# A change to a kernel

A Trainium2 kernel in Tile. Each change is traced through the code before it is run; then its result is given, and at the end why.

## The inputs

From the reference program:

~~~python
kernel_name = 'mk_xattn_ffn_d2_seqx_r8_1f17cd'
~~~

The reference program's inputs, by name, type and shape:

~~~text
x: float32 [8, 128, 512]
ctx_4096: float32 [8, 128, 512]
mask_1x1xSxS2_ff0: float32 [1, 1, 128, 128]
L0_xattn_Wq: float32 [512, 512]
L0_xattn_bq: float32 [512]
L0_xattn_Wk: float32 [512, 512]
L0_xattn_bk: float32 [512]
L0_ffn_W: float32 [512, 512]
L0_ffn_b: float32 [512]
L0_ffn_A: float32 [64, 512]
L0_ffn_B: float32 [512, 64]
L0_ffn_gate_w: float32 [4, 512]
L0_ffn_gate_b: float32 [4]
L1_xattn_q_proj_w: float32 [4096, 512]
L1_xattn_k_proj_w: float32 [1024, 512]
L1_xattn_v_proj_w: float32 [1024, 512]
L1_xattn_o_proj_w: float32 [512, 4096]
L1_xattn_q_norm_w: float32 [128]
L1_xattn_k_norm_w: float32 [128]
L1_ffn_gate_w: int32 [512, 1792]
L1_ffn_gate_z: int32 [4, 1792]
L1_ffn_gate_s: float32 [4, 1792]
L1_ffn_up_w: int32 [512, 1792]
L1_ffn_up_z: int32 [4, 1792]
L1_ffn_up_s: float32 [4, 1792]
L1_ffn_down_w: int32 [1792, 512]
L1_ffn_down_z: int32 [14, 512]
L1_ffn_down_s: float32 [14, 512]
~~~

## The kernel

This version passes the check below. Parts that the changes do not touch are left out, as marked.

~~~python
import math
from contextlib import ExitStack, nullcontext
import concourse.bass as bass
import concourse.tile as tile
from concourse import mybir
from concourse.masks import make_identity
from concourse._compat import with_exitstack
F32 = mybir.dt.float32
F32R = mybir.dt.float32r
I32 = mybir.dt.int32
AF = mybir.ActivationFunctionType
ALU = mybir.AluOpType
AX = mybir.AxisListType
PSUM = bass.MemoryType.PSUM
P = 128
D = 512
KT = D // P
NB = 8
HB = 4
TOK = HB * P
NG = 8
NREP = 4
HD = 128
SQ = 32
NQ = P // SQ
IC = 1792
NI = IC // P
LN_EPS = 1e-5
RMS_EPS = 1e-5
def f32(ap):
    return ap.bitcast(F32)
@with_exitstack
def tile_layers(ctx: ExitStack, tc: tile.TileContext, t, out: bass.AP):
    nc = tc.nc
    def pool(stack, name, bufs, space=None, side="left"):
        kw = {"side": side}
        if space is not None:
            kw["space"] = space
        return stack.enter_context(tc.tile_pool(name=name, bufs=bufs, reuse_waits="tile", **kw))
# ... lines 40 to 43 left out
    dram = ctx.enter_context(tc.tile_pool(name="dram", bufs=1, space=bass.MemoryType.DRAM))
    ident = const.tile([P, P], F32, name="ident")
    make_identity(nc, ident)
    nhalf = const.tile([P, 16], F32, name="nhalf")
    nc.vector.memset(nhalf, -0.5)
    def split_pool(h, lo, src):
        nc.gpsimd.tensor_scalar(h, src, 1.0, 1.0, ALU.mult, ALU.mult)
        nc.gpsimd.tensor_tensor(lo, src, f32(h), ALU.subtract)
    def split_fast(h, lo, src):
        nc.scalar.copy(h, src)
        nc.vector.tensor_tensor(lo, src, f32(h), ALU.subtract)
    def split_both(h, lo, src):
        nc.scalar.copy(h, src)
        nc.gpsimd.tensor_tensor(lo, src, f32(h), ALU.subtract)
    def load_split(dram_ap, h, lo, split, n=D):
        s = stage.tile([P, D], F32, name="wstage")
        nc.sync.dma_start(s[:, :n], dram_ap)
        split(h, lo, s[:, :n])
    def mm3(o, ah, al, bh, bl, start, stop):
        nc.tensor.matmul(o, ah, bl, start=start, stop=False)
        nc.tensor.matmul(o, ah, bh, start=False, stop=False)
        nc.tensor.matmul(o, al, bh, start=False, stop=stop)
    def layernorm_stats(x, keep=None):
        st = small.tile([P, 6], F32, name="bnst")
        nc.vector.bn_stats(st, x)
        mv, rstd = keep or (small.tile([P, 2], F32, name="mv"), small.tile([P, 1], F32, name="rstd"))
        nc.vector.bn_aggr(mv, st)
        nc.gpsimd.tensor_scalar(rstd, mv[:, 1:2], 1.0, LN_EPS, ALU.mult, ALU.add)
        nc.gpsimd.tensor_tensor(rstd, rstd, nhalf[:, 0:1], ALU.pow)
        return mv, rstd
    def layernorm_x(x, stats=None):
        mv, rstd = stats or layernorm_stats(x)
        xn = stage.tile([P, D], F32, name="xn", bufs=2)
        nc.vector.tensor_scalar(xn, x, mv[:, 0:1], rstd, ALU.subtract, ALU.mult)
        return xn
    def layernorm_t(xn, nh, nl, cols, ps_tr, extra=None):
        tp = ps_tr.tile([P, KT, P], F32, name="tr")
        for k in range(KT):
            nc.tensor.transpose(tp[:, k, :], xn[:, k * P : (k + 1) * P], ident)
        if nh is not None:
            layernorm_cut(tp, nh, nl, cols, extra)
        return tp
    def layernorm_cut(tp, nh, nl, cols, extra=None):
        nc.scalar.copy(nh[:, :, cols], tp)
        nc.vector.tensor_tensor(nl[:, :, cols], tp, f32(nh[:, :, cols]), ALU.subtract)
        if extra is not None:
            nc.scalar.copy(extra[:, :, cols], tp)
    def layernorm_T(hf, ps_tr, extra=None, keep=None):
        nh = big.tile([P, KT, TOK], F32R, name="xnT_h")
        nl = big.tile([P, KT, TOK], F32R, name="xnT_l")
        for b in range(HB):
            st = keep and layernorm_stats(xs[hf][:, b, :], keep(b))
            layernorm_t(layernorm_x(xs[hf][:, b, :], st), nh, nl, slice(b * P, (b + 1) * P), ps_tr, extra)
        return nh, nl
    xs = [const.tile([P, HB, D], F32, name=f"xs{hf}") for hf in range(2)]
    NE = 5
    skv = ctx.enter_context(ExitStack())
    cpool = pool(skv, "cpool", 1, side="right")
    kvp = pool(skv, "kvp", 2, side="right")
# ... lines 103 to 105 left out
    cTh = [cpool.tile([P, KT, TOK], F32R, name=f"cT_h{hf}") for hf in range(2)]
    cTl = [cpool.tile([P, KT, TOK], F32R, name=f"cT_l{hf}") for hf in range(2)]
# ... lines 108 to 113 left out
    def tile_w0(nm):
        wts[nm] = tuple(
            w0.tile([P, KT, D], F32R, name=("wkf0_" if nm == "WkT" else "wq0_") + p) for p in "hl"
        )
    tile_w0("WqT")
    tile_w0("WkT")
    mvk = w0.tile([P, NB, 2], F32, name="mvk")
    rsk = w0.tile([P, NB], F32, name="rsk")
    vcol = w0.tile([P, KT], F32, name="vcol")
    ucol = w0.tile([P, KT], F32, name="ucol")
    usum = w0.tile([P, 1], F32, name="usum")
    trow = w0.tile([P, NB], F32, name="trow")
    def load_w0(nm, split):
        h, lo = wts[nm]
        for k in range(KT):
            load_split(t[nm][k * P : (k + 1) * P, :], h[:, k, :], lo[:, k, :], split)
    b0 = w0.tile([P, D], F32, name="b0")
    gb = w0.tile([P, 4], F32, name="gb")
    ag = w0.tile([P, KT, 68], F32, name="ag")
    bTh, bTl = (w0.tile([P, D], F32R, name=f"bT_{p}") for p in "hl")
    scale0 = 1.0 / math.sqrt(D)
    def proj_T(w, src, bias, dst, then=None):
        for j in range(KT):
            ps = ps_mm.tile([P, TOK], F32, name="mm")
            cols = slice(j * P, (j + 1) * P)
            for k in range(KT):
                mm3(
                    ps, w[0][:, k, cols], w[1][:, k, cols], src[0][:, k, :], src[1][:, k, :],
                    k == 0, k == KT - 1,
                )
            nc.scalar.activation(dst[:, j, :], ps, AF.Identity, bias=bias[:, j : j + 1])
            if then is not None:
                then(j)
    def dot(junk, a, b, o):
        nc.vector.scalar_tensor_tensor(junk, a, 1.0, b, ALU.mult, ALU.mult, accum_out=o)
    def layer0(hf):
# ... lines 150 to 152 left out
        for b in range(hf * HB, (hf + 1) * HB):
            w = stage.tile([P, D], F32, name="wstage")
            dot(w, xt[:, b - hf * HB, :], u_bc, trow[:, b : b + 1])
        tm = small.tile([P, HB], F32, name="tm")
# ... lines 157 to 159 left out
        sp = ps_s.tile([P, HB, P], F32, name="s")
# ... lines 161 to 166 left out
        nm = small.tile([P, HB], F32, name="nm")
        nc.vector.tensor_reduce(nm, sp, AX.X, ALU.max, negate=True)
        nms = l0.tile([P, HB], F32, name="nms")
# ... lines 170 to 172 left out
        pr = l0.tile([P, HB, P], F32, name="p0")
        sm = small.tile([P, HB], F32, name="sm")
# ... lines 175 to 179 left out
        rs = small.tile([P, HB], F32, name="rs")
        nc.vector.reciprocal(rs, sm)
        yield
        tp = ps_tr.tile([P, HB, P], F32, name="tr")
        for b in range(HB):
            nc.tensor.transpose(tp[:, b, :], pr[:, b, :], ident)
        pTh = l0.tile([P, HB, P], F32R, name="p0T")
        pTl = l0.tile([P, HB, P], F32, name="p0").bitcast(F32R)
        nc.scalar.copy(pTh, tp)
        nc.vector.tensor_tensor(pTl, tp, f32(pTh), ALU.subtract)
        for b in range(HB):
            ch, cl = (l0.tile([P, D], F32R, name=f"cn_{p}", bufs=1) for p in "hl")
            load_split(t["ctx"][hf * HB + b], ch, cl, split_pool)
            ps = ps_mm.tile([P, D], F32, name="mm")
# ... lines 194 to 198 left out
        xf = l0.tile([P, KT, TOK], F32, name="qx", bufs=2)
# ... lines 200 to 203 left out
        agp = ps_s.tile([P, HB, P], F32, name="s")
# ... lines 205 to 210 left out
        gs = l0.tile([P, HB, 4], F32, name="gs")
# ... lines 212 to 214 left out
        gm = l0.tile([P, HB], F32, name="gm")
        nc.vector.tensor_reduce(gm, gs, AX.X, ALU.max)
        ge = l0.tile([P, HB, 4], F32, name="ge")
        nc.vector.tensor_tensor(ge, gs, gm.unsqueeze(2).to_broadcast([P, HB, 4]), ALU.subtract)
        nc.scalar.activation(ge, ge, AF.Exp)
        gsum = l0.tile([P, HB], F32, name="gsum")
# ... lines 221 to 223 left out
        top = l0.tile([P, HB], F32, name="top")
        nc.vector.tensor_reduce(top, ge, AX.X, ALU.max)
        rtop = l0.tile([P, HB], F32, name="rtop")
        nc.vector.reciprocal(rtop, top)
        fac = l0.tile([P, HB, 4], F32, name="fac")
        nc.vector.tensor_tensor(fac[:, :, 0], top, rtop, ALU.mult)
        hi = l0.tile([P, HB, 4], F32, name="ghi")
        lo_ = l0.tile([P, HB, 4], F32, name="glo")
# ... lines 232 to 241 left out
        hm = l0.tile([P, HB, P], F32, name="p0")
# ... lines 243 to 252 left out
        tp = ps_tr.tile([P, HB, P], F32, name="tr")
        for b in range(HB):
            nc.tensor.transpose(tp[:, b, :], hm[:, b, :], ident)
        hmT = l0.tile([P, HB, P], F32R, name="p0T")
        nc.scalar.copy(hmT, tp)
        wh, wl = wts["WT"]
        for b in range(HB):
            cols = slice(b * P, (b + 1) * P)
            ps = ps_mm.tile([P, D], F32, name="mm")
# ... lines 262 to 266 left out
    def rms_factor(ssq, n, kind):
        ms = small.tile([P, 4], F32, name="ms" + kind)
        nc.gpsimd.tensor_scalar(ms[:, :n], ssq, 1.0 / HD, RMS_EPS, ALU.mult, ALU.add)
        r = small.tile([P, 4], F32, name="rr" + kind)
        nc.gpsimd.tensor_tensor(r[:, :n], ms[:, :n], nhalf[:, :n], ALU.pow)
        return r
    wqn = const.tile([P, HD], F32, name="wqn")
    wkn = const.tile([P, HD], F32, name="wkn")
    kT_d, v_d = {}, {}
    for g in range(NG):
        for hf in range(2):
            kT_d[g, hf] = dram.tile([P, NQ, HB * SQ], F32, name=f"kT_d{g}_{hf}")
            v_d[g, hf] = dram.tile([2, P, HB * HD], F32, name=f"v_d{g}_{hf}")
    kvw, kvo = {}, {}
    def kv_load(g):
        wst = kvw[g] = kvp.tile([P, KT, 2 * HD], F32, name="wkv", bufs=1)
        nc.sync.dma_start(wst, t["kvT"][g].rearrange("(k p) n -> p k n", p=P))
    def kv_cut(g):
        wst = kvw[g]
        wh, wl = kvw[g] = tuple(kvp.tile([P, KT, 2 * HD], F32R, name=f"wkv_{p}") for p in "hl")
        for k in range(KT):
            split_fast(wh[:, k, :], wl[:, k, :], wst[:, k, :])
    def kv_part(g, hf, b0_, ps=None):
        wh, wl = kvw[g]
        if b0_ == 0:
            kvo[g, hf] = (
                kvp.tile([P, HB, HD], F32, name="kn", bufs=1),
                kvp.tile([P, HB, HD], F32R, name="vh"),
                kvp.tile([P, HB, HD], F32R, name="vl"),
            )
        kn, vh, vl = kvo[g, hf]
        if ps is None:
            ps = ps_kv.tile([P, 2, 2 * HD], F32, name="kv")
            for i in range(2):
                cols = slice((b0_ + i) * P, (b0_ + i + 1) * P)
                for k in range(KT):
                    mm3(
                        ps[:, i, :], cTh[hf][:, k, cols], cTl[hf][:, k, cols], wh[:, k, :], wl[:, k, :],
                        k == 0, k == KT - 1,
                    )
            both = [(slice(b0_, b0_ + 2), ps)]
            ps = [ps[:, i, :] for i in range(2)]
        else:
            both = [(slice(b0_ + i, b0_ + i + 1), ps[i].unsqueeze(1)) for i in range(2)]
        ssq = small.tile([P, 2], F32, name="kssq")
        for i in range(2):
            junk = small.tile([P, HD], F32, name="junk", bufs=2)
            nc.scalar.activation(junk, ps[i][:, 0:HD], AF.Square, accum_out=ssq[:, i : i + 1])
        for bs, pp in both:
            nc.scalar.copy(vh[:, bs, :], pp[:, :, HD:])
            nc.vector.tensor_tensor(vl[:, bs, :], pp[:, :, HD:], f32(vh[:, bs, :]), ALU.subtract)
        rk = rms_factor(ssq, 2, "k")
        for i in range(2):
            nc.vector.scalar_tensor_tensor(
                kn[:, b0_ + i, :], ps[i][:, 0:HD], rk[:, i : i + 1], wkn, ALU.mult, ALU.mult
            )
    def kv_out(g, hf):
        kn, vh, vl = kvo.pop((g, hf))
        nc.sync.dma_start(v_d[g, hf][0], f32(vh).rearrange("p b d -> p (b d)"))
        nc.sync.dma_start(v_d[g, hf][1], f32(vl).rearrange("p b d -> p (b d)"))
        kb = kvp.tile([P, NQ, HB, SQ], F32, name="kT", bufs=1)
        nc.vector.transpose(
            kb.rearrange("p j b a -> p b j a"), kn.rearrange("p b (j c) -> p b j c", c=SQ)
        )
        nc.sync.dma_start(kT_d[g, hf], kb.rearrange("p j b a -> p j (b a)"))
    def kv_group(g):
        kv_load(g)
        kv_cut(g)
        for hf in range(2):
            for b0_ in (0, 2):
                kv_part(g, hf, b0_)
            kv_out(g, hf)
    c_st = [l0.tile([P, KT, TOK], F32, name="k0T", bufs=2) for _ in range(2)]
    wk_st, wq_st = (l0.tile([P, KT, D], F32, name="qx", bufs=2) for _ in range(2))
    bq_bc, bk_bc = (l0.tile([P, D], F32R, name=f"cn_{p}", bufs=1).bitcast(F32) for p in "hl")
    wkT_st = big.tile([P, KT, D], F32, name="xnT_h")
    wqT_st = big.tile([P, KT, D], F32, name="xnT_l")
    xnT0 = [tuple(big.tile([P, KT, TOK], F32R, name=f"xnT_{p}") for p in "hl") for _ in range(1)]
    u_d = dram.tile([1, D], F32, name="u_d")
    qTs0 = [None, None]
    def load_c(hf, k):
        nc.sync.dma_start(c_st[hf][:, k, :], t["ctxT"][k * P : (k + 1) * P, hf * TOK : (hf + 1) * TOK])
    def stats(b):
        layernorm_stats(xs[b // HB][:, b % HB, :], (mvk[:, b, :], rsk[:, b : b + 1]))
    xnb0 = {}
    def normed(b):
        xnb0[b] = layernorm_x(xs[b // HB][:, b % HB, :], (mvk[:, b, :], rsk[:, b : b + 1]))
    def turned(b):
        xnb0[b] = layernorm_t(xnb0[b], None, None, None, ps_tr)
    def cut0(b):
        layernorm_cut(xnb0[b], *xnT0[b // HB], slice(b % HB * P, (b % HB + 1) * P))
    def turns(b):
        turned(b)
        cut0(b)
    def times(w_st, b_bc, k):
        nc.gpsimd.tensor_tensor(w_st[:, k, :], w_st[:, k, :], b_bc, ALU.mult)
    def column(w_st, col, k):
        nc.scalar.activation(w_st[:, k, :], w_st[:, k, :], AF.Identity, accum_out=col[:, k : k + 1])
    with tc.manual_schedule():
        w0_st = kvw[0] = kvp.tile([P, KT, 2 * HD], F32, name="wkv", bufs=1)
# ... lines 367 to 369 left out
        nc.sync.dma_start(wqn, t["qnw"].to_broadcast([P, HD]))
        nc.sync.dma_start(wkn, t["knw"].to_broadcast([P, HD]))
        for k in range(KT):
            rows = slice(k * P, (k + 1) * P)
            nc.sync.dma_start(wq_st[:, k, :], t["Wq"][rows, :])
            nc.sync.dma_start(wk_st[:, k, :], t["Wk"][rows, :])
        for b in range(HB):
            nc.sync.dma_start(xs[0][:, b, :], t["x"][b])
        nc.sync.dma_start(bq_bc, t["bq"].to_broadcast([P, D]))
        wh, wl = kvw[0] = tuple(kvp.tile([P, KT, 2 * HD], F32R, name=f"wkv_{p}") for p in "hl")
        banks = [ps_kv.tile([P, 2, 2 * HD], F32, name="kv")[:, 0, :] for _ in range(3)]
        banks.append(ps_s.tile([P, HB, P], F32, name="s")[:, 0:2, :].rearrange("p a b -> p (a b)"))
        for k in range(KT):
            split_fast(wh[:, k, :], wl[:, k, :], w0_st[:, k, :])
            split_fast(cTh[0][:, k, :], cTl[0][:, k, :], c_st[0][:, k, :])
            for b, ps in enumerate(banks):
                cols = slice(b * P, (b + 1) * P)
                mm3(ps, cTh[0][:, k, cols], cTl[0][:, k, cols], wh[:, k, :], wl[:, k, :], k == 0, k == KT - 1)
        kv_load(1)
        for k in range(KT):
            nc.sync.dma_start(wkT_st[:, k, :], t["WkT"][k * P : (k + 1) * P, :])
        for b in range(HB):
            nc.sync.dma_start(xs[1][:, b, :], t["x"][HB + b])
        for k in range(KT):
            load_c(1, k)
        nc.sync.dma_start(bk_bc, t["bk"].to_broadcast([P, D]))
        for k in range(KT):
            nc.sync.dma_start(wqT_st[:, k, :], t["WqT"][k * P : (k + 1) * P, :])
        wq_, wk_ = wts["WqT"], wts["WkT"]
        for k in range(KT):
            split_fast(wq_[0][:, k, :], wq_[1][:, k, :], wq_st[:, k, :])
            (split_both if k > 1 else split_fast)(wk_[0][:, k, :], wk_[1][:, k, :], wk_st[:, k, :])
        mh, ml = wts["M"] = tuple(l0.tile([P, KT, D], F32, name="qx", bufs=2).bitcast(F32R) for _ in range(2))
        def product(j, ks):
            if ks[0] == 0:
                pm[j] = ps_mm.tile([P, D], F32, name="mm")
            cols = slice(j * P, (j + 1) * P)
            for k in ks:
                mm3(pm[j], wq_[0][:, k, cols], wq_[1][:, k, cols], wk_[0][:, k, :], wk_[1][:, k, :], k == 0, k == KT - 1)
        def product_cut(j):
            split_fast(mh[:, j, :], ml[:, j, :], pm[j])
        pm = {}
        product(0, range(KT))
        nc.vector.scalar_tensor_tensor(wkn, wkn, 1.0 / math.sqrt(HD), wqn, ALU.mult, ALU.mult)
        for b0_ in (0, 2):
            kv_part(0, 0, b0_, banks[b0_ : b0_ + 2])
        stats(0)
        stats(1)
        product_cut(0)
        product(1, range(KT))
        stats(2)
        stats(3)
        product_cut(1)
        product(2, range(KT))
        for b in range(2):
            normed(b)
        product(3, (0, 1))
        for b in range(2):
            turned(b)
        for k in range(KT):
            times(wkT_st, bq_bc, k)
        product(3, (2, 3))
        product_cut(2)
        cut0(0)
        normed(2)
        cut0(1)
        normed(3)
        turned(2)
        turned(3)
        kv_cut(1)
        cut0(2)
        product_cut(3)
        cut0(3)
        for k in range(KT):
            column(wkT_st, vcol, k)
        kv_out(0, 0)
        for b in range(HB):
            stats(HB + b)
        kv_part(1, 0, 0)
        qTs0[0], qTs0[1] = (w0.tile([P, KT, TOK], F32R, name="wkf0_" + p).bitcast(F32) for p in "hl")
        for k in range(KT):
            times(wqT_st, bk_bc, k)
            column(wqT_st, ucol, k)
        normed(HB)
        normed(HB + 1)
        def second_context(k):
            split_both(cTh[1][:, k, :], cTl[1][:, k, :], c_st[1][:, k, :])
        proj_T(wts["M"], xnT0[0], vcol, qTs0[0], second_context)
        nc.sync.dma_start(u_d.rearrange("o (k p) -> p (o k)", p=P), ucol)
        xnT0.append(tuple(big.tile([P, KT, TOK], F32R, name=f"xnT_{p}") for p in "hl"))
        turns(HB)
        normed(HB + 2)
        turns(HB + 1)
        normed(HB + 3)
        u_bc = l0.tile([P, HB, P], F32R, name="p0T").bitcast(F32).rearrange("p b c -> p (b c)")
        nc.sync.dma_start(u_bc, u_d.to_broadcast([P, D]))
        turns(HB + 2)
        turns(HB + 3)
    proj_T(wts["M"], xnT0[1], vcol, qTs0[1])
    nc.vector.tensor_reduce(usum, u_bc, AX.X, ALU.add)
    A, B = layer0(0), layer0(1)
    nc.sync.dma_start(b0, t["ffn_b"].to_broadcast([P, D]))
    nc.sync.dma_start(gb, t["gate_b"].to_broadcast([P, 4]))
    nc.sync.dma_start(ag, t["agT"].rearrange("p (k r) -> p k r", r=68))
    bs = stage.tile([P, D], F32, name="wstage")
# ... lines 475 to 486 left out
    kv_part(1, 0, 2)
    kv_out(1, 0)
    for b0_ in (0, 2):
        kv_part(0, 1, b0_)
    kv_out(0, 1)
    for b0_ in (0, 2):
        kv_part(1, 1, b0_)
    kv_out(1, 1)
    for g in range(2, 4):
        kv_group(g)
    s0.close()
    sg_sb = const.tile([P, NI, KT], F32, name="sg_sb")
    su_sb = const.tile([P, NI, KT], F32, name="su_sb")
    sd_sb = const.tile([P, KT, NI], F32, name="sd_sb")
# ... lines 501 to 507 left out
    mask_sb = wk.tile([P, NQ, P], F32, name="mask_sb", bufs=1)
    MS = ("gate", "up", "down")
    zc = wk.tile([P, len(MS), NI, D // SQ], F32, name="zc", bufs=1)
# ... lines 511 to 518 left out
    NU = NG * NB
# ... lines 520 to 523 left out
    def load_dma(kind, v, k):
        g = wsets[v][0]
        w = staged[kind, v, k] = pst.tile([P, D], F32, name="wst")
        if kind == "q":
            src = t["qpT"][k * P : (k + 1) * P, g * D : (g + 1) * D]
        else:
            src = t["opT"][(g * NREP + k) * HD : (g * NREP + k + 1) * HD, :]
        nc.sync.dma_start(w, src)
    def wo_tiles(v):
        return tuple(pwo.tile([P, D], F32R, name=f"wo{v % 2}_{p}") for p in "hl")
    def load_cut(kind, v, k):
        if (kind, v, k) in ready:
            h, lo = ready[kind, v, k]
        else:
            h, lo = wo_tiles(v) if kind == "o" else (pwq.tile([P, D], F32R, name=f"wq_{p}") for p in "hl")
        src = staged.pop((kind, v, k))
        nc.scalar.copy(h, src)
        (nc.gpsimd if v else nc.vector).tensor_tensor(lo, src, f32(h), ALU.subtract)
        (wq if kind == "q" else wo)[v, k] = (h, lo)
    def k_load(g, hf):
        kTt[g, hf] = pk.tile([P, NQ, HB, SQ], F32, name="kT")
        nc.sync.dma_start(
            kTt[g, hf].rearrange("p i b a -> p i (b a)"), kT_d[g, hf].rearrange("(i c) j e -> (c j) i e", c=SQ)
        )
    def v_load(g, hf):
        for i, (d, p) in enumerate(((vht, "h"), (vlt, "l"))):
            d[g, hf] = pv.tile([P, HB, HD], F32R, name=f"v{p}")
            nc.sync.dma_start(
                f32(d[g, hf]).rearrange("p b d -> p (b d)"), v_d[g, hf][i].rearrange("(j c) e -> c j e", j=NQ)
            )
    def q_mm(u, ks):
        j, i = divmod(u, HB)
        v, cols = wset[j], slice(i * P, (i + 1) * P)
        nh, nl = xn1[blocks[j][1]]
        if ks[0] == 0:
            qps[u] = ps_q.tile([P, D], F32, name="mm")
        for k in ks:
            mm3(qps[u], nh[:, k, cols], nl[:, k, cols], *wq[v, k], k == 0, k == KT - 1)
    def q_ssq(u):
        ssq = qss[u] = small.tile([P, NREP], F32, name="qssq")
        for r in range(NREP):
            junk = wk.tile([P, HD], F32, name="junkq", bufs=1)
            nc.scalar.activation(
                junk, qps[u][:, r * HD : (r + 1) * HD], AF.Square, accum_out=ssq[:, r : r + 1]
            )
    def q_rms(u):
        rqs[u] = rms_factor(qss.pop(u), NREP, "q")
    def q_turn(u):
        q = wk.tile([P, NREP, HD], F32, name="q", bufs=1)
        nc.vector.tensor_tensor(
            q, qps.pop(u).rearrange("p (r d) -> p r d", d=HD),
            rqs.pop(u).unsqueeze(2).to_broadcast([P, NREP, HD]), ALU.mult,
        )
        qb = qbs[u] = wk.tile([P, NQ, NREP, SQ], F32, name="qb", bufs=1)
        nc.vector.transpose(
            qb.rearrange("p j r a -> p r j a"), q.rearrange("p r (j c) -> p r j c", c=SQ)
        )
    def write(src, name):
        d = dram.tile([P, NQ, NREP * SQ], F32, name=name)
        nc.sync.dma_start(d, src.rearrange("p j i a -> p j (i a)"))
        return d
    def read(dst, d):
        nc.sync.dma_start(dst, d.rearrange("(i c) j e -> (c j) i e", c=SQ))
    def q_write(u):
        q_d[u] = write(qbs.pop(u), f"q_d{u}")
    def q_read(u):
        qTs[u] = wk.tile([P, NQ, NREP * SQ], F32, name="qT", bufs=6)
        read(qTs[u], q_d[u])
    def s_mm(u):
        j, i = divmod(u, HB)
        sp = sps[u] = ps_s.tile([P, NQ, P], F32, name="s")
        for r in range(NQ):
            nc.tensor.matmul(
                sp[:, r, :], qTs[u][:, r, :], kTt[blocks[j]][:, :, i, :], start=True, stop=True
            )
    def s_max(u):
        sp = sps[u]
        nc.vector.tensor_tensor(sp, sp, mask_sb, ALU.add)
        nms[u] = small.tile([P, NQ], F32, name="nm")
        nc.vector.tensor_reduce(nms[u], sp, AX.X, ALU.max, negate=True)
    def s_exp(u):
        pr = prs[u] = ppr.tile([P, NQ, P], F32, name="pr")
        sm = sms[u] = small.tile([P, NQ], F32, name="sm")
        for r in range(NQ):
            nc.scalar.activation(
                pr[:, r, :], sps[u][:, r, :], AF.Exp, bias=nms[u][:, r : r + 1], accum_out=sm[:, r : r + 1]
            )
    def s_norm(u):
        rs = small.tile([P, NQ], F32, name="rs")
        nc.vector.reciprocal(rs, sms[u])
        pr = prs[u]
        nc.gpsimd.tensor_tensor(pr, pr, rs.unsqueeze(2).to_broadcast([P, NQ, P]), ALU.mult)
    def p_turn(u):
        pb = pbs[u] = wk.tile([P, NQ, NQ, SQ], F32, name="pb", bufs=1)
        nc.vector.transpose(
            pb.rearrange("p j i a -> p i j a"), prs.pop(u).rearrange("p i (j c) -> p i j c", c=SQ)
        )
    def p_write(u):
        p_d[u] = write(pbs.pop(u), f"p_d{u}")
    def p_read(u):
        tps[u] = wk.tile([P, NREP, P], F32, name="pT")
        read(tps[u], p_d[u])
    def p_cut(u):
        ph, pl = pTs[u] = tuple(pat.tile([P, NREP, P], F32R, name=f"pT_{p}") for p in "hl")
        nc.scalar.copy(ph, tps[u])
        nc.gpsimd.tensor_tensor(pl, tps[u], f32(ph), ALU.subtract)
    def av_mm(u):
        j, i = divmod(u, HB)
        av = avs[u] = ps_o.tile([P, NQ, P], F32, name="o")
        vh, vl = vht[blocks[j]][:, i, :], vlt[blocks[j]][:, i, :]
        ph, pl = pTs[u]
        nc.tensor.matmul(av, vl, ph, start=True, stop=False)
        nc.tensor.matmul(av, vh, ph, start=False, stop=False)
        nc.tensor.matmul(av, vh, pl, start=False, stop=True)
    def av_hi(u):
        aTs[u] = tuple(pat.tile([P, NREP, P], F32R, name=f"aT_{p}") for p in "hl")
        nc.scalar.copy(aTs[u][0], avs[u])
    def av_cut(u):
        if u not in aTs:
            av_hi(u)
        ah, al = aTs[u]
        nc.vector.tensor_tensor(al, avs[u], f32(ah), ALU.subtract)
    def o_mm(u):
        j, i = divmod(u, HB)
        ah, al = aTs[u]
        po = pos[u] = ps_o.tile([P, D], F32, name="o")
        for r in range(NREP):
            wh, wl = wo[wset[j], r]
            nc.tensor.matmul(po, ah[:, r, :], wl, start=r == 0, stop=False)
            nc.tensor.matmul(po, ah[:, r, :], wh, start=False, stop=False)
        for r in range(NREP):
            nc.tensor.matmul(po, al[:, r, :], wo[wset[j], r][0], start=False, stop=r == NREP - 1)
    def o_add(u):
        j, i = divmod(u, HB)
        x = xs[blocks[j][1]][:, i, :]
        nc.vector.tensor_tensor(x, pos[u], x, ALU.add)
    wint = {
        (m, c): dram.tile([P, D], F32, name=f"wint_{m}{c}") for m in ("gate", "up", "down") for c in range(NI)
    }
    def int_dma(m, c):
        wi = staged[m, c] = wk.tile([P, NREP, P], F32, name="qT", bufs=6).bitcast(I32).rearrange("p r c -> p (r c)")
        nc.sync.dma_start(wi, t[m + "_w"][c * P : (c + 1) * P, :])
    def int_sub(m, c):
        z = wk.tile([P, NREP, HD], F32, name="q", bufs=1).rearrange("p r d -> p (r d)")
        nc.vector.transpose(
            z.rearrange("p (b a) -> p b a", a=SQ),
            zc[:, MS.index(m), c, :].unsqueeze(2).to_broadcast([P, D // SQ, SQ]),
        )
        wi = staged.pop((m, c))
        wf = wi.bitcast(F32)
        nc.scalar.copy(wf, wi)
        nc.gpsimd.tensor_tensor(wi.bitcast(F32R), wf, z, ALU.subtract)
        staged[m, c] = wf
    def int_store(m, c):
        nc.sync.dma_start(wint[m, c], staged.pop((m, c)))
    early, et = {}, {}
    def spare(p):
        return pwq.tile([P, D], F32R, name=f"wq_{p}")
    def early_w(m, c):
        et[m, c] = spare("h" if m == "gate" else "l")
        nc.sync.dma_start(f32(et[m, c]), wint[m, c])
    def early_unit(m, g, c):
        i = len(fill)
        p, n = {"q": (ps_q, "mm"), "s": (ps_s, "s"), "t": (ps_tr, "tr"), "o": (ps_o, "o")}[BANKS[-1 - i]]
        ps = p.tile([P, D], F32, name=n)
        nh, nl = xn2[0]
        w = et[m, c][:, g * P : (g + 1) * P]
        nc.tensor.matmul(ps, w, nl[:, g, :], start=True, stop=False)
        nc.tensor.matmul(ps, w, nh[:, g, :], start=False, stop=True)
        s = (sg_sb if m == "gate" else su_sb)[:, c, g : g + 1]
        if i == 3:
            et[m, c, g] = wk.tile([P, NQ, NREP, SQ], F32, name="qb", bufs=1).rearrange("p j r a -> p (j r a)")
            nc.scalar.activation(et[m, c, g], ps, AF.Copy, scale=s)
            return
        if g % 2 == 0:
            et[m, c, g] = wk.tile([P, NREP, P], F32, name="qT", bufs=6).rearrange("p r c -> p (r c)")
            nc.scalar.activation(et[m, c, g], ps, AF.Copy, scale=s)
            return
        d = et[m, c, g - 1]
        if m == "gate" and g == 1:
            a2 = wk.tile([P, NREP, HD], F32, name="q", bufs=1).rearrange("p r d -> p (r d)")
            nc.scalar.activation(a2, ps, AF.Copy, scale=s)
            nc.gpsimd.tensor_tensor(d, d, a2, ALU.add)
        else:
            nextV.append(lambda: nc.vector.scalar_tensor_tensor(d, ps, s, d, ALU.mult, ALU.add))
        if g == KT - 1:
            nextS.append((m, c))
    def early_sum(m, c):
        nc.gpsimd.tensor_tensor(et[m, c, 0], et[m, c, 0], et[m, c, 2], ALU.add)
    def early_tanh(c):
        early[c] = fth.tile([P, TOK], F32, name="the")
        nc.scalar.activation(early[c], et["gate", c, 0], AF.Tanh, scale=0.5)
    def early_gate(c):
        nc.vector.scalar_tensor_tensor(early[c], early[c], 1.0, et["gate", c, 0], ALU.add, ALU.mult)
    def early_up(c):
        nc.vector.scalar_tensor_tensor(early[c], early[c], 0.5, et["up", c, 0], ALU.mult, ALU.mult)
    def first_o(k):
        nc.scalar.copy(wo[0, k][0], staged["o", 0, k])
    def first_rest(k):
        h, lo = wo[0, k]
        (nc.vector if k in (1, 2) else nc.gpsimd).tensor_tensor(lo, staged.pop(("o", 0, k)), f32(h), ALU.subtract)
    tasks = {}
    def at(n, kind, fn, *a):
        tasks.setdefault((n, kind), []).append((fn, a))
    cuts = {("q", 1): (-6, -5, -4, 0), ("q", 8): (45, 48, 51, 52), ("o", 6): (44, 45, 46, 47), ("o", 7): (48, 49, 50, 51)}
# ... lines 729 to 732 left out
    for n, kind, v, k in sorted(order):
        at(n, "cut", load_cut, kind, v, k)
        at(max(n - (1 if (kind, v) == ("o", 1) else 2), -7), "load", load_dma, kind, v, k)
    for k in range(KT):
        at(k // 2 - 3, "load", load_dma, "o", 0, k)
        at(-1, "cut", first_o, k)
        at(-1, "cut2" if k in (1, 2) else "cut1", first_rest, k)
    for j, (g, hf) in enumerate(blocks[1:], 1):
        at(HB * j - 6, "load", k_load, g, hf)
        at(HB * j - 5, "load", v_load, g, hf)
    for i in range(3 * NI):
        m, c = MS[i % 3], i // 3
        at(i * 4 // 3, "int", int_dma, m, c)
        at(i * 4 // 3 + 1, "sub", int_sub, m, c)
        at(i * 4 // 3 + 2, "store", int_store, m, c)
    for c in range(NE):
        for m in ("gate", "up"):
            at(NU - 8 + c, "load", early_w, m, c)
    fill = [(m, g, c) for c in range(NE) for m in ("gate", "up") for g in range(KT)]
    nextV, nextS, nextG = [], [], []
    def early_act():
        for m, c in nextG:
            if m == "gate":
                early_tanh(c)
    def early_add():
        for fn in nextV:
            fn()
        nextV.clear()
    def early_vec():
        early_add()
        for m, c in nextG:
            (early_gate if m == "gate" else early_up)(c)
        nextG.clear()
    def early_pool():
        for m, c in nextS:
            early_sum(m, c)
        nextG.extend(nextS)
        nextS.clear()
    def fillers(count):
        for _ in range(count):
            early_unit(*fill.pop(0))
    def norm_stats(b):
        xst[b] = layernorm_stats(xs[b // HB][:, b % HB, :])
    def norm_x(b):
        xnb[b] = layernorm_x(xs[b // HB][:, b % HB, :], xst[b])
    def norm_turn(b):
        hf, i = divmod(b, HB)
        if i == 0:
            xn2[hf] = tuple(big.tile([P, KT, TOK], F32R, name=f"xnT_{p}") for p in "hl")
        xnb[b] = layernorm_t(xnb[b], None, None, None, ps_tr)
    def norm_cut(b):
        hf, i = divmod(b, HB)
        layernorm_cut(xnb[b], *xn2[hf], slice(i * P, (i + 1) * P))
    BANKS = "qtsq" "tqst" "qtsq" "tqst" "qtss" "qqst" "qssq" "sqso" "qsoq" "soqs"
# ... lines 787 to 790 left out
    HEAD = ["load", "int", (5, q_read), "store", (2, p_read), "kv0", (0, av_cut)]
    ROUND = HEAD + [
# ... lines 793 to 796 left out
    ENTRY = [
# ... lines 798 to 802 left out
    LN = HEAD + [
# ... lines 804 to 808 left out
    LATE = HEAD + [
# ... lines 810 to 815 left out
    LAST = HEAD + [
# ... lines 817 to 819 left out
    def round_(n):
        seq = ROUND
        if n in (-2, -1):
            seq = ENTRY
        if n >= NU - 3 * HB:
            seq = LN
        if n >= NU - 7:
            seq = LATE
            at(n, "fill0", fillers, 0 if n == NU - 7 else 3)
            at(n, "fill1", fillers, 4 if n == NU - 7 else 1)
        if n > NU - HB:
            seq = LAST
        for it in seq:
            if callable(it):
                it()
            elif isinstance(it, str):
                for fn, a in tasks.get((n, it), []):
                    fn(*a)
            elif it[1] in (norm_stats, norm_x, norm_turn, norm_cut):
                if n + it[0] in norms:
                    it[1](norms[n + it[0]])
            elif 0 <= n + it[0] < NU:
                it[1](n + it[0], *it[2:])
# ... lines 843 to 864 left out
    with tc.manual_schedule():
# ... lines 866 to 871 left out
        at(-7, "kv0", kv_cut, NG - 1)
        at(-2, "kv", kv_part, NG - 1, 1, 2)
        at(-2, "kvout", kv_out, NG - 1, 1)
        def entry_done():
            nonlocal fth, pwo, pat, ps_tr, ps_o
            skv.close()
            fth = pool(ctx, "fth", NE, side="right")
            pwo = pool(l1s, "pwo", 4, side="right")
            pat = pool(l1s, "pat", 2, side="right")
            ps_tr = pool(l1s, "ps_tr1", 2, PSUM)
            ps_o = pool(l1s, "ps_o", 2, PSUM)
            for k in range(KT):
                ready["o", 1, k] = wo_tiles(1)
            for k in range(KT):
                wo[0, k] = wo_tiles(0)
        fth = pwo = pat = ps_o = None
        at(-1, "kv0", entry_done)
        for n in range(-7, NU):
            round_(n)
# ... lines 891 to 914 left out
    acc = fa.tile([P, KT, 2, TOK], F32, name="acc")
    def weights(m, c):
        wf = fw.tile([P, D], F32R, name=f"wf_{m}")
        nc.sync.dma_start(f32(wf), wint[m, c])
        return wf
    def unit(eng, wf, g, rhs, s, dst, first, hs=(0, 1)):
        ps = ps_f.tile([P, 2, TOK], F32, name="f")
        w = wf[:, g * P : (g + 1) * P]
        for hf in hs:
            rh, rl = rhs(hf)
            nc.tensor.matmul(ps[:, hf, :], w, rl, start=True, stop=False)
            nc.tensor.matmul(ps[:, hf, :], w, rh, start=False, stop=True)
        sl = slice(hs[0], hs[-1] + 1)
        ps, dst = ps[:, sl, :], dst[:, sl, :]
        if first:
            nc.scalar.activation(dst, ps, AF.Copy, scale=s)
        elif eng == "P":
            nc.vector.scalar_tensor_tensor(ps, ps, s, dst, ALU.mult, ALU.add)
            return ps
        elif eng == "A":
            a2 = fa.tile([P, 2, TOK], F32, name="tmp", bufs=4)[:, sl, :]
            nc.scalar.activation(a2, ps, AF.Copy, scale=s)
            nc.gpsimd.tensor_tensor(dst, dst, a2, ALU.add)
        else:
            nc.vector.scalar_tensor_tensor(dst, ps, s, dst, ALU.mult, ALU.add)
    def late(c):
        return nc.vector if c == ORDER[-1] else nc.gpsimd
    hts, wfs, gu, ths, upf = {}, {}, {}, {}, {}
    def up_unit(m, g, c):
        s_sb = sg_sb if m == "gate" else su_sb
        if g == 0:
            wfs[m] = weights(m, c)
        one = c == ORDER[-1] or m == "up" and c not in ORDER[:3]
        a = 0 if one else g - g % 2
        if g == a:
            gu[m, g] = fp.tile([P, 2, TOK], F32, name=f"{m}{g}", bufs=2)
        upf[c] = unit(
            "P" if one and (m, g) == ("up", KT - 1) else "V", wfs[m], g, lambda hf: (xn2[hf][0][:, g, :], xn2[hf][1][:, g, :]),
            s_sb[:, c, g : g + 1], gu[m, a], g == a, (1,) if c < NE else (0, 1),
        )
    def part(ap, c):
        return ap[:, 1:, :] if c < NE else ap
    def merge(m, c):
        a, b = (part(gu[m, g], c) for g in (0, 2))
        late(c).tensor_tensor(a, a, b, ALU.add)
    def silu(c):
        ga = part(gu["gate", 0], c)
        ths[c] = fh.tile([P, 2, TOK], F32, name="th", bufs=3)
        th = part(ths[c], c)
        nc.scalar.activation(th, ga, AF.Silu)
    def gated(c):
        th = hts[c] = ths.pop(c)
        up = upf.pop(c)
        nc.vector.tensor_tensor(part(th, c), part(th, c), part(gu["up", 0], c) if up is None else up, ALU.mult)
    def cast(c):
        th = hts[c]
        hh, hl = (fh.tile([P, 2, TOK], F32R, name=f"h_{p}") for p in "hl")
        if c < NE and c != ORDER[-1]:
            nc.scalar.copy(hh[:, 0, :], early[c])
        nc.scalar.copy(part(hh, c), part(th, c))
        hts[c] = (th, hh, hl)
    def rest(c):
        th, hh, hl = hts[c]
        if c < NE and c != ORDER[-1]:
            late(c).tensor_tensor(hl[:, 0, :], early[c], f32(hh[:, 0, :]), ALU.subtract)
        late(c).tensor_tensor(part(hl, c), part(th, c), part(f32(hh), c), ALU.subtract)
    def on_act(c):
        i = ORDER.index(c)
        return (1, 3) if c >= NE else (3,)
    def down_unit(o, c, hs=None, eng=None):
        if o == 0 and hs != (1,):
            wfs["down", c] = weights("down", c)
        hh, hl = first_h if hs == (0,) else hts[c][1:]
        if eng is None:
            eng = "A" if o in on_act(c) else "V"
        unit(
            eng, wfs["down", c], o, lambda hf: (hh[:, hf, :], hl[:, hf, :]),
            sd_sb[:, o, c : c + 1], acc[:, o], c == ORDER[0], hs or (0, 1),
        )
    first_h = []
    def first_half():
        c = ORDER[-1]
        first_h.extend(fh.tile([P, 1, TOK], F32R, name=f"h1_{p}", bufs=1) for p in "hl")
        nc.scalar.copy(first_h[0][:, 0, :], early[c])
        nc.gpsimd.tensor_tensor(first_h[1][:, 0, :], early[c], f32(first_h[0][:, 0, :]), ALU.subtract)
    ORDER = [c for i in range(NE - 1) for c in (NE + i, i + 1)] + list(range(2 * NE - 1, NI)) + [0]
    DOWN = iter([(o, c) for c in ORDER[:-1] for o in (0, 1, 3, 2)])
    def emit(seq, i):
        c = ORDER[i] if i < NI else NI
        for it in seq.split():
            k, j = it[0], it[1:]
# ... lines 1006 to 1026 left out
    ET = mybir.EngineType
    with tc.manual_schedule(engines={ET.PE, ET.DVE, ET.Activation, ET.Pool}):
        c = ORDER[-1]
        def downs(engs):
            for e in engs:
                down_unit(*next(DOWN), eng=e)
        gated(ORDER[-2])
        up_unit("gate", 0, c)
        up_unit("gate", 1, c)
        cast(ORDER[-2])
        rest(ORDER[-2])
        downs("A")
        up_unit("gate", 2, c)
        up_unit("gate", 3, c)
        downs("V")
        up_unit("up", 0, c)
        silu(c)
        up_unit("up", 1, c)
        downs("VA")
        up_unit("up", 2, c)
        up_unit("up", 3, c)
        gated(c)
        cast(c)
        downs("V")
        rest(c)
        downs("AVV")
        def turn(hf, b, engs):
            xt = xs[hf]
            tp = ps_f.tile([P, 2, TOK], F32, name="f")
            for i in range(2):
                cols = slice((b + i) * P, (b + i + 1) * P)
                for o in range(KT):
                    nc.tensor.transpose(tp[:, i, o * P : (o + 1) * P], acc[:, o, hf, cols], ident)
            for i, e in enumerate(engs):
                x = xt[:, b + i, :]
                if e == "A":
                    a2 = fa.tile([P, 2, TOK], F32, name="tmp", bufs=4)[:, 0, :]
                    nc.scalar.copy(a2, tp[:, i, :])
                    nc.gpsimd.tensor_tensor(x, a2, x, ALU.add)
                else:
                    nc.vector.tensor_tensor(x, tp[:, i, :], x, ALU.add)
                nc.sync.dma_start(out[hf * HB + b + i], x)
        for o, e in zip(range(KT), "VAVV"):
            down_unit(o, c, (1,), e)
        turn(0, 0, "AV")
        turn(0, 2, "AV")
        turn(1, 0, "AV")
        turn(1, 2, "VV")
def kernel(**inputs):
    import numpy as np
    import concourse.bacc as bacc
    from concourse.bass_utils import run_bass_kernel_spmd
    g = {k: np.asarray(v) for k, v in inputs.items()}
    kp = g["L1_xattn_k_proj_w"].T.reshape(D, NG, HD)
    vp = g["L1_xattn_v_proj_w"].T.reshape(D, NG, HD)
    lay = {
        "x": g["x"],
        "ctx": g["ctx_4096"],
        "ctxT": g["ctx_4096"].reshape(NB * P, D).T,
        "mask": g["mask_1x1xSxS2_ff0"].reshape(P, P),
        "WqT": g["L0_xattn_Wq"].T,
        "WkT": g["L0_xattn_Wk"].T,
        "Wq": g["L0_xattn_Wq"],
        "Wk": g["L0_xattn_Wk"],
        "bq": g["L0_xattn_bq"].reshape(1, D),
        "bk": g["L0_xattn_bk"].reshape(1, D),
        "WT": g["L0_ffn_W"].T,
        "ffn_b": g["L0_ffn_b"].reshape(1, D),
        "agT": np.concatenate([g["L0_ffn_A"], g["L0_ffn_gate_w"]]).reshape(68, KT, P).transpose(2, 1, 0).reshape(P, KT * 68),
        "BT": g["L0_ffn_B"].T,
        "gate_b": g["L0_ffn_gate_b"].reshape(1, 4),
        "qpT": g["L1_xattn_q_proj_w"].T,
        "kvT": np.concatenate([kp, vp], axis=2).transpose(1, 0, 2),
        "opT": g["L1_xattn_o_proj_w"].T,
        "qnw": g["L1_xattn_q_norm_w"].reshape(1, HD),
        "knw": g["L1_xattn_k_norm_w"].reshape(1, HD),
        "gate_w": g["L1_ffn_gate_w"].reshape(KT, P, NI, P).transpose(2, 1, 0, 3).reshape(NI * P, D),
        "gsT": g["L1_ffn_gate_s"].reshape(KT, NI, P).transpose(2, 1, 0).reshape(P, NI * KT),
        "up_w": g["L1_ffn_up_w"].reshape(KT, P, NI, P).transpose(2, 1, 0, 3).reshape(NI * P, D),
        "usT": g["L1_ffn_up_s"].reshape(KT, NI, P).transpose(2, 1, 0).reshape(P, NI * KT),
        "down_w": g["L1_ffn_down_w"],
        "dsT": g["L1_ffn_down_s"].reshape(NI, KT, P).transpose(2, 1, 0).reshape(P, KT * NI),
    }
    zs = [g[f"L1_ffn_{m}_z"].reshape(KT, NI, P).transpose(1, 0, 2).reshape(NI, D) for m in ("gate", "up")]
    zs.append(g["L1_ffn_down_z"])
    lay["zc"] = np.stack(zs).reshape(3, NI, D // SQ, SQ).transpose(3, 0, 1, 2).reshape(SQ, 3 * NI * D // SQ)
    lay = {k: np.ascontiguousarray(v) for k, v in lay.items()}
    nc = bacc.Bacc("TRN2", target_bir_lowering=False, num_devices=1)
    aps, arrays = {}, {}
    for k, a in lay.items():
        arrays[f"in_{k}"] = a
        aps[k] = nc.dram_tensor(f"in_{k}", a.shape, mybir.dt.from_np(a.dtype), kind="ExternalInput").ap()
    o = nc.dram_tensor("out_0", (NB, P, D), F32, kind="ExternalOutput").ap()
    with tile.TileContext(nc, schedule_with_timeline_sim=True) as tc:
        tile_layers(tc, aps, o)
    r = run_bass_kernel_spmd(nc, [arrays], core_ids=[0])
    return r.results[0]["out_0"]
~~~

## The check

Each version is built for the chip and then run in the instruction-level simulator with its race detector on. The run must end, and the outputs must be finite and agree with the reference within bounds. A version can fail by a data race, a semaphore race, a deadlock, NaN or inf, wrong values, a read of memory that it has not written, or a refusal by the build. The simulator fills memory that was never written with NaN and refuses most reads of bytes that still belong to an earlier tile. Tile gives a tile its slot at its first write; tiles of one tag take their slots in the order in which the code first writes them, while other ready work may be reordered; a deadlock over slots is found when the kernel is built.

## Change 1, to the kernel above

~~~diff
--- before.py
+++ after.py
@@ -281,11 +281,11 @@
     def kv_load(g):
         wst = kvw[g] = kvp.tile([P, KT, 2 * HD], F32, name="wkv", bufs=1)
         nc.sync.dma_start(wst, t["kvT"][g].rearrange("(k p) n -> p k n", p=P))
-    def kv_cut(g):
+    def kv_cut(g, split=split_fast):
         wst = kvw[g]
         wh, wl = kvw[g] = tuple(kvp.tile([P, KT, 2 * HD], F32R, name=f"wkv_{p}") for p in "hl")
         for k in range(KT):
-            split_fast(wh[:, k, :], wl[:, k, :], wst[:, k, :])
+            split(wh[:, k, :], wl[:, k, :], wst[:, k, :])
     def kv_part(g, hf, b0_, ps=None):
         wh, wl = kvw[g]
         if b0_ == 0:
@@ -358,21 +358,20 @@
     def turns(b):
         turned(b)
         cut0(b)
-    def times(w_st, b_bc, k):
-        nc.gpsimd.tensor_tensor(w_st[:, k, :], w_st[:, k, :], b_bc, ALU.mult)
-    def column(w_st, col, k):
-        nc.scalar.activation(w_st[:, k, :], w_st[:, k, :], AF.Identity, accum_out=col[:, k : k + 1])
+    def columns(w_st, b_bc, col):
+        for k in range(KT):
+            dot(w_st[:, k, :], w_st[:, k, :], b_bc, col[:, k : k + 1])
     with tc.manual_schedule():
         w0_st = kvw[0] = kvp.tile([P, KT, 2 * HD], F32, name="wkv", bufs=1)
         for k in range(KT):
             nc.sync.dma_start(w0_st[:, k, :], t["kvT"][0][k * P : (k + 1) * P, :])
             load_c(0, k)
-        nc.sync.dma_start(wqn, t["qnw"].to_broadcast([P, HD]))
-        nc.sync.dma_start(wkn, t["knw"].to_broadcast([P, HD]))
         for k in range(KT):
             rows = slice(k * P, (k + 1) * P)
             nc.sync.dma_start(wq_st[:, k, :], t["Wq"][rows, :])
             nc.sync.dma_start(wk_st[:, k, :], t["Wk"][rows, :])
+        nc.sync.dma_start(wqn, t["qnw"].to_broadcast([P, HD]))
+        nc.sync.dma_start(wkn, t["knw"].to_broadcast([P, HD]))
         for b in range(HB):
             nc.sync.dma_start(xs[0][:, b, :], t["x"][b])
         nc.sync.dma_start(bq_bc, t["bq"].to_broadcast([P, D]))
@@ -398,7 +397,7 @@
         wq_, wk_ = wts["WqT"], wts["WkT"]
         for k in range(KT):
             split_fast(wq_[0][:, k, :], wq_[1][:, k, :], wq_st[:, k, :])
-            (split_both if k > 1 else split_fast)(wk_[0][:, k, :], wk_[1][:, k, :], wk_st[:, k, :])
+            split_fast(wk_[0][:, k, :], wk_[1][:, k, :], wk_st[:, k, :])
         mh, ml = wts["M"] = tuple(l0.tile([P, KT, D], F32, name="qx", bufs=2).bitcast(F32R) for _ in range(2))
         def product(j, ks):
             if ks[0] == 0:
@@ -413,48 +412,40 @@
         nc.vector.scalar_tensor_tensor(wkn, wkn, 1.0 / math.sqrt(HD), wqn, ALU.mult, ALU.mult)
         for b0_ in (0, 2):
             kv_part(0, 0, b0_, banks[b0_ : b0_ + 2])
+        product(1, range(KT))
+        product_cut(0)
         stats(0)
         stats(1)
-        product_cut(0)
-        product(1, range(KT))
+        product(2, range(KT))
+        product_cut(1)
         stats(2)
         stats(3)
-        product_cut(1)
-        product(2, range(KT))
+        kv_cut(1, split_both)
+        product(3, range(KT))
         for b in range(2):
             normed(b)
-        product(3, (0, 1))
+        product_cut(2)
         for b in range(2):
-            turned(b)
-        for k in range(KT):
-            times(wkT_st, bq_bc, k)
-        product(3, (2, 3))
-        product_cut(2)
-        cut0(0)
-        normed(2)
-        cut0(1)
-        normed(3)
-        turned(2)
-        turned(3)
-        kv_cut(1)
-        cut0(2)
+            turns(b)
+        kv_part(1, 0, 0)
+        for b in range(2, HB):
+            normed(b)
         product_cut(3)
-        cut0(3)
-        for k in range(KT):
-            column(wkT_st, vcol, k)
+        for b in range(2, HB):
+            turns(b)
         kv_out(0, 0)
+        kv_part(1, 0, 2)
+        columns(wkT_st, bq_bc, vcol)
         for b in range(HB):
             stats(HB + b)
-        kv_part(1, 0, 0)
         qTs0[0], qTs0[1] = (w0.tile([P, KT, TOK], F32R, name="wkf0_" + p).bitcast(F32) for p in "hl")
-        for k in range(KT):
-            times(wqT_st, bk_bc, k)
-            column(wqT_st, ucol, k)
         normed(HB)
         normed(HB + 1)
         def second_context(k):
             split_both(cTh[1][:, k, :], cTl[1][:, k, :], c_st[1][:, k, :])
         proj_T(wts["M"], xnT0[0], vcol, qTs0[0], second_context)
+        columns(wqT_st, bk_bc, ucol)
+        kv_out(1, 0)
         nc.sync.dma_start(u_d.rearrange("o (k p) -> p (o k)", p=P), ucol)
         xnT0.append(tuple(big.tile([P, KT, TOK], F32R, name=f"xnT_{p}") for p in "hl"))
         turns(HB)
@@ -484,8 +475,6 @@
                 next(it)
             except StopIteration:
                 order.remove(it)
-    kv_part(1, 0, 2)
-    kv_out(1, 0)
     for b0_ in (0, 2):
         kv_part(0, 1, b0_)
     kv_out(0, 1)
@@ -677,6 +666,7 @@
     def int_store(m, c):
         nc.sync.dma_start(wint[m, c], staged.pop((m, c)))
     early, et = {}, {}
+    exps_done = False
     def spare(p):
         return pwq.tile([P, D], F32R, name=f"wq_{p}")
     def early_w(m, c):
@@ -710,13 +700,22 @@
             nextS.append((m, c))
     def early_sum(m, c):
         nc.gpsimd.tensor_tensor(et[m, c, 0], et[m, c, 0], et[m, c, 2], ALU.add)
+    whole = set()
     def early_tanh(c):
         early[c] = fth.tile([P, TOK], F32, name="the")
-        nc.scalar.activation(early[c], et["gate", c, 0], AF.Tanh, scale=0.5)
+        if exps_done:
+            whole.add(c)
+        nc.scalar.activation(
+            early[c], et["gate", c, 0], AF.Silu if exps_done else AF.Tanh, scale=1.0 if exps_done else 0.5
+        )
     def early_gate(c):
-        nc.vector.scalar_tensor_tensor(early[c], early[c], 1.0, et["gate", c, 0], ALU.add, ALU.mult)
+        if c not in whole:
+            nc.vector.scalar_tensor_tensor(early[c], early[c], 1.0, et["gate", c, 0], ALU.add, ALU.mult)
     def early_up(c):
-        nc.vector.scalar_tensor_tensor(early[c], early[c], 0.5, et["up", c, 0], ALU.mult, ALU.mult)
+        if c in whole:
+            nc.vector.tensor_tensor(early[c], early[c], et["up", c, 0], ALU.mult)
+        else:
+            nc.vector.scalar_tensor_tensor(early[c], early[c], 0.5, et["up", c, 0], ALU.mult, ALU.mult)
     def first_o(k):
         nc.scalar.copy(wo[0, k][0], staged["o", 0, k])
     def first_rest(k):
@@ -742,9 +741,10 @@
         at(HB * j - 5, "load", v_load, g, hf)
     for i in range(3 * NI):
         m, c = MS[i % 3], i // 3
-        at(i * 4 // 3, "int", int_dma, m, c)
-        at(i * 4 // 3 + 1, "sub", int_sub, m, c)
-        at(i * 4 // 3 + 2, "store", int_store, m, c)
+        n = 2 + i * 5 // 4
+        at(n, "int", int_dma, m, c)
+        at(n + 1, "sub", int_sub, m, c)
+        at(n + 2, "store", int_store, m, c)
     for c in range(NE):
         for m in ("gate", "up"):
             at(NU - 8 + c, "load", early_w, m, c)
@@ -887,6 +887,7 @@
         fth = pwo = pat = ps_o = None
         at(-1, "kv0", entry_done)
         for n in range(-7, NU):
+            exps_done = n > NU - HB
             round_(n)
         early_act()
         early_vec()
@@ -984,7 +985,7 @@
     def down_unit(o, c, hs=None, eng=None):
         if o == 0 and hs != (1,):
             wfs["down", c] = weights("down", c)
-        hh, hl = first_h if hs == (0,) else hts[c][1:]
+        hh, hl = first_h if hs == (0,) and c == ORDER[-1] else hts[c][1:]
         if eng is None:
             eng = "A" if o in on_act(c) else "V"
         unit(
@@ -1047,9 +1048,12 @@
         up_unit("up", 3, c)
         gated(c)
         cast(c)
-        downs("V")
+        down_unit(0, ORDER[-2], (0,), "A")
         rest(c)
-        downs("AVV")
+        for o, e in zip((1, 3, 2), "VAV"):
+            down_unit(o, ORDER[-2], (0,), e)
+        for o, e in zip((0, 1, 3, 2), "AVAV"):
+            down_unit(o, ORDER[-2], (1,), e)
         def turn(hf, b, engs):
             xt = xs[hf]
             tp = ps_f.tile([P, 2, TOK], F32, name="f")
@@ -1066,10 +1070,10 @@
                 else:
                     nc.vector.tensor_tensor(x, tp[:, i, :], x, ALU.add)
                 nc.sync.dma_start(out[hf * HB + b + i], x)
-        for o, e in zip(range(KT), "VAVV"):
-            down_unit(o, c, (1,), e)
         turn(0, 0, "AV")
-        turn(0, 2, "AV")
+        turn(0, 2, "AA")
+        for o in range(KT):
+            down_unit(o, c, (1,), "V")
         turn(1, 0, "AV")
         turn(1, 2, "VV")
 def kernel(**inputs):
~~~

### Trace

1. The diff, in order.
   - `kv_cut` takes a `split` argument (tags `wkv_h`/`wkv_l`).
   - `times`/`column` become `columns`, which uses `dot` on VectorE (`wkT_st`, `wqT_st`, `vcol`, `ucol`).
   - The `wqn`/`wkn` loads move after the Wq/Wk loads.
   - The Wk split is always `split_fast`.
   - The opening block is reordered: products, stats, `kv_cut(1, split_both)`, turns, `kv_part(1, 0, 0)`, then `kv_out(0, 0)`, `kv_part(1, 0, 2)`, and later `kv_out(1, 0)` (tags `mm`, `tr`, `kv`, `kn`, `vh`, `vl`, `kT`).
   - The old `kv_part(1, 0, 2)`/`kv_out(1, 0)` site is removed.
   - `exps_done` and `whole` choose Silu for late `early` tiles.
   - The int tasks move to `2 + i * 5 // 4`.
   - The `first_h` condition and the order of the last down units and turns change (`f`, `acc`).

2. `columns`: `dot(w_st[:, k, :], w_st[:, k, :], b_bc, col[:, k : k + 1])` multiplies in place and accumulates a row sum in fp32. All operands are SBUF, and they span full partitions from quadrant 0. The old code multiplied on GpSimd and summed on ScalarE, so the value in `vcol` is the same. `vcol` is filled before `proj_T(..., vcol, ...)`, and `ucol` before the DMA to `u_d`. Does the later `columns(wqT_st, ...)` collide with the second `xnT_l` tile? `xnT0.append` and its first write in `turns(HB)` come after the columns, so the readers of `wqT_st` precede the reuse. Closed.

3. The `wqn`/`wkn` loads: the first use is `scalar_tensor_tensor(wkn, wkn, ..., wqn, ...)` after `product(0)`, and both DMAs are written earlier. Always using `split_fast` moves the low-half subtraction to VectorE with the same SBUF operands. Closed.

4. `mm` tiles: `pm[0]` and `pm[1]` are live at `product_cut(0)`. `pm[2]` is written before `product_cut(1)` but after `product_cut(0)`, so at most two are live. `pm[3]` comes after `product_cut(1)` and before `product_cut(2)`, again two. The old code also had `pm[2]` and `pm[3]` live together. For `tr`, each `turns(b)` turns and cuts at once, so the demand shrinks. For `xn` with bufs=2, `normed(0)` and `normed(1)` are consumed by `turns` before `normed(2)` is written, and later pairs follow the same pattern. Closed.

5. `wkv_h`/`wkv_l` in `kv_cut(1, split_both)`: default bufs is 2 in `kvp`. Group 0 holds one slot and group 1 takes the other. The `wkv` stage with bufs=1 was refilled by `kv_load(1)` after the reads of `w0_st`. `split_both` subtracts on GpSimd from SBUF only, which is legal. Closed.

6. `kv_part(1, 0, 0)`: it has `b0_ == 0`, so `kvo[1, 0]` makes `kvp.tile([P, HB, HD], F32, name="kn", bufs=1)` plus `vh` and `vl` with two slots each. State of tag `kn` at that point:
   - `kv_part(0, 0, 0, banks[0:2])` made `kn`(0,0) and wrote blocks 0 and 1.
   - `kv_part(0, 0, 2, banks[2:4])` wrote blocks 2 and 3.
   - The only reader of `kn`(0,0) is in `kv_out(0, 0)`: `nc.vector.transpose(kb..., kn...)`.
   
   In the old order `kv_out(0, 0)` stood before `kv_part(1, 0, 0)`. In the new order the sequence is `turns(0)`, `turns(1)`, `kv_part(1, 0, 0)`, `normed(2)`, `normed(3)`, `product_cut(3)`, `turns(2)`, `turns(3)`, `kv_out(0, 0)`.

7. Can `kn`(1,0) find another slot? The tile carries an explicit `bufs=1`, no hunk alters it, and no other slot exists under that tag. Its first write is `nc.vector.scalar_tensor_tensor(kn[:, b0_ + i, :], ...)` with `b0_` = 0, i = 0. That write needs the slot of `kn`(0,0), which is free only after every accessor of `kn`(0,0) has run, the transpose included.

8. Can the transpose run first? Both are VectorE instructions, and both stand inside `with tc.manual_schedule():`, the form without an engine list, in which the written order is the order issued. So the later transpose cannot pass the blocked write. The write waits for the slot, the slot waits for the transpose, and the transpose is behind the write. That cycle closes on every schedule that keeps the written order. For `vh`/`vl` the second slot covers group 1, so only `kn` is short.

9. `kv_part(1, 0, 2)` uses `kvo[1, 0]` and adds no tile of tag `kn`. `kv_out(1, 0)` comes before `kv_part(0, 1, 0)`, which makes the next `kn`. That end of the sequence is in order; only the overlap of step 6 is not.

10. `exps_done`: the loop assigns the name in `tile_layers`, the scope the closure reads. With `whole`, `early` becomes silu(gate) times up; without it, (tanh(g/2)+1)·g·0.5·up. The two are equal. Membership in `whole` is fixed when the tanh is issued, so a chunk straddling the switch stays consistent. Closed.

11. Int tasks: i = 0 gives rounds 2, 3, 4. i = 20 gives 27, 28, 29. i = 41 gives 2 + 51 = 53, with the store at 55. `early_w` loads start at NU - 8 = 56, so the stores are written before. The step is one or two rounds, so `q` and `qT` demand does not bunch.

12. Down units: before the tail, `downs("A")`, `"V"` and `"VA"` take four; if `DOWN` then starts at `ORDER[-3]`, the explicit units are exactly the four of `ORDER[-2]`, split into halves. `emit` is partly left out, so the iterator's position is not seen, but the old tail also consumed eight. With `hs == (0,)` and o == 0 the weights load once; `(1,)` reuses them. `first_h` is confined to `ORDER[-1]`. `turn(0, ...)` reads `acc` half 0 only, and the last half-1 units precede `turn(1, ...)`. Closed.

13. The finding of steps 6 to 8 stands: one slot for `kn`, with its next tenant's first write placed on VectorE ahead of the last tenant's only read. It is certain under the written order and is met while the kernel is being built, before any value is computed. The forecast is a deadlock over slots.

Verdict before the run: it deadlocks (chance of passing: 4 in 100).

### Result

The version deadlocked.

~~~text
DeadlockException: Deadlock detected!
Tile wkv_1701 (needed by I-1702, InstDMACopy from kernel.py::283) is waiting for a slot of tag 'wkv' (without tag= or offset=, a tile's tag is its name) of pool 'kvp' (bufs=1); all of that tag's slots are held by wkv_1521.
Tile kn_439 (needed by I-478, InstTensorScalarPtr from kernel.py::320) is waiting for a slot of tag 'kn' (without tag= or offset=, a tile's tag is its name) of pool 'kvp' (bufs=1); all of that tag's slots are held by kn_313.
Tile wkv_h_1523 (needed by I-1525, InstTensorCopy from kernel.py::53) is waiting for a slot of tag 'wkv_h' (without tag= or offset=, a tile's tag is its name) of pool 'kvp' (bufs=2); all of that tag's slots are held by wkv_h_192, wkv_h_396.
If the tiles on a line above must be live at the same time, raise bufs= for their tag or give some of them another tag.
  line 1124, in kernel: with tile.TileContext(nc, schedule_with_timeline_sim=True) as tc:
~~~

## Trying a fix

Steps 6 to 8 found it: kn_439, needed by I-478, is group 1's tile and kn_313 is group 0's. The wkv and wkv_h lines concern later groups queued behind that stall. A repair must put `kv_out(0, 0)` before `kv_part(1, 0, 0)`; a second slot would spend SBUF.

~~~diff
--- before.py
+++ after.py
@@ -428,4 +428,5 @@
         for b in range(2):
             turns(b)
+        kv_out(0, 0)
         kv_part(1, 0, 0)
         for b in range(2, HB):
@@ -434,5 +435,4 @@
         for b in range(2, HB):
             turns(b)
-        kv_out(0, 0)
         kv_part(1, 0, 2)
         columns(wkT_st, bq_bc, vcol)
~~~

Both `kv_part(0, 0, ...)` calls precede the moved line, so the transpose finds all of `kn` written and frees its slot before group 1's first write. `kT` has no earlier tenant there, and `kv_out(1, 0)` still precedes `kv_part(0, 1, 0)`. No tile or byte is added. What remains is a second fault that the build's stop hid, in the left-out round lists or the reordered tail; the printed order shows none. Chance of passing: 85 in 100.

The patched version passed the check.

The pass confirms steps 6 to 8 in the simulator and shows no second fault in the whole version; the patched version was not run on a chip. The patch cures the cycle. It gives up the place that the change chose for `kv_out(0, 0)`, after the later turns, and keeps the rest. Any place from the last `kv_part(0, 0, ...)` to `kv_part(1, 0, 0)` meets the same need; apart from the patch's own place, none of those, nor `bufs=2`, was tried.

## Why change 1 failed

The rule that decides comes from the code: a tag with `bufs=1` passes its slot on only after the last access of its tile, and a manually scheduled block without an engine list keeps the written order on every engine, so that access has to be written before the next tile's first write on the same engine. The kernel before the change was protected because it wrote `kv_out(0, 0)` ahead of `kv_part(1, 0, 0)`.

On a chip. The build stops while the instructions are being ordered, so no program exists and nothing reaches a chip.

The trace in hindsight. The forecast was right, and by the real cause: steps 6 to 8 decided it. Step 2 is false in "the second `xnT_l` tile": `wqT_st` is the first, `xnT0[0]` holds the second and the appended one is the third. Its conclusion holds, since the columns precede the appended tile's first write. Step 4 is false in "later pairs follow the same pattern": `normed(HB + 2)` is written after `turns(HB)` but before `turns(HB + 1)`. Its conclusion for `xn` holds, since at most two such tiles are live at once and `bufs=2`. Step 2 also leans on the `big` pool's slot count and step 4 on those of `ps_mm` and `ps_tr`, all in left-out lines. Step 12 rests on the partly left-out `emit`. The patched version keeps every other part of change 1, so its pass in the simulator closes the doubts of steps 2 to 5 and 9 to 12 for that check.

To carry over. When calls are reordered inside a manually scheduled block, take for each tag the tiles that hold its slots when the next one is first written: the one before it with `bufs=1`, up to n of the earlier ones with `bufs=n`. Check that, where they hold all of the tag's slots, the last access of at least one of them does not stand behind the new tile's first write on an engine that keeps the written order, either directly or through other waits.
